# A change to a kernel

A Trainium2 kernel in raw Bass. Each change is traced through the code before it is run; then its result is given, and at the end why.

## The inputs

From the reference program:

~~~python
kernel_name = 'mk_decoder_postln_d4_seqx_r8_1b4884'
~~~

The reference program's inputs, by name, type and shape:

~~~text
x: float32 [128, 64, 128]
ctx_1024: float32 [128, 64, 128]
mask_BxS2_ik0: int32 [128, 64]
mask_Bx1xSxS2_bk0: bool [128, 1, 64, 64]
L0_attn_gate_w: float32 [128, 8]
L0_attn_gate_b: float32 [8]
L0_attn_w1: float32 [8, 128, 512]
L0_attn_b1: float32 [8, 512]
L0_attn_w2: float32 [8, 512, 128]
L0_attn_b2: float32 [8, 128]
L0_xattn_Wq: float32 [128, 128]
L0_xattn_bq: float32 [128]
L0_xattn_Wk: float32 [128, 128]
L0_xattn_bk: float32 [128]
L0_xattn_Wv: float32 [128, 128]
L0_xattn_bv: float32 [128]
L0_ffn_W1: float32 [512, 128]
L0_ffn_b1: float32 [512]
L0_ffn_W2: float32 [128, 512]
L0_ffn_b2: float32 [128]
L1_attn_Wq: float32 [128, 128]
L1_attn_Wk: float32 [128, 128]
L1_attn_Wv: float32 [128, 128]
L1_attn_Wo: float32 [128, 128]
L1_attn_lambda_q1: float32 [8]
L1_attn_lambda_k1: float32 [8]
L1_attn_lambda_q2: float32 [8]
L1_attn_lambda_k2: float32 [8]
L1_xattn_W_q: float32 [128, 128]
L1_xattn_W_k: float32 [128, 128]
L1_xattn_W_v: float32 [128, 128]
L1_xattn_b_v: float32 [128]
L1_xattn_W_o: float32 [128, 128]
L1_xattn_b_o: float32 [128]
L1_ffn_router_w: float32 [32, 128]
L1_ffn_router_b: float32 [32]
L1_ffn_weights1: float32 [32, 128, 32]
L1_ffn_bias1: float32 [32, 32]
L1_ffn_weights2: float32 [32, 32, 128]
L1_ffn_bias2: float32 [32, 128]
L2_attn_Wq: float32 [128, 128]
L2_attn_Wk: float32 [64, 128]
L2_attn_Wv: float32 [64, 128]
L2_attn_Wo: float32 [128, 128]
L2_attn_bo: float32 [128]
L2_xattn_q_w: float32 [128, 128]
L2_xattn_q_b: float32 [128]
L2_xattn_k_w: float32 [128, 128]
L2_xattn_k_b: float32 [128]
L2_xattn_v_w: float32 [128, 128]
L2_xattn_v_b: float32 [128]
L2_ffn_dw_kernel: float32 [128, 1, 3]
L2_ffn_dw_bias: float32 [128]
L2_ffn_pw_w: float32 [128, 128]
L2_ffn_pw_b: float32 [128]
L2_ffn_router_w: float32 [8, 128]
L2_ffn_router_b: float32 [8]
L2_ffn_expert_w: float32 [8, 128, 128]
L2_ffn_expert_b: float32 [8, 128]
L2_ffn_out_w: float32 [128, 128]
L2_ffn_out_b: float32 [128]
L2_ffn_norm_w: float32 [128]
L2_ffn_ff_down_w: float32 [32, 128]
L2_ffn_ff_down_b: float32 [32]
L2_ffn_ff_up_w: float32 [128, 32]
L2_ffn_ff_up_b: float32 [128]
L3_attn_W_qkva: float32 [384, 128]
L3_attn_gamma: float32 [128]
L3_xattn_Wq: float32 [128, 128]
L3_xattn_bq: float32 [128]
L3_xattn_Wk: float32 [128, 128]
L3_xattn_bk: float32 [128]
L3_xattn_Wv: float32 [128, 128]
L3_xattn_bv: float32 [128]
L3_xattn_Wo: float32 [128, 128]
L3_xattn_bo: float32 [128]
L3_ffn_wg: float32 [128, 8]
L3_ffn_W1: float32 [8, 128, 512]
L3_ffn_b1: float32 [8, 512]
L3_ffn_W2: float32 [8, 512, 128]
L3_ffn_b2: float32 [8, 128]
~~~

## The kernel

This version passes the check below. Parts that the changes do not touch are left out, as marked.

~~~python
import math
from contextlib import ExitStack
import numpy as np
import concourse.bass as bass
from concourse import mybir
N_SUBLAYERS = tuple(range(1, 13))
ALU = mybir.AluOpType
ACT = mybir.ActivationFunctionType
F32 = mybir.dt.float32
BF16 = mybir.dt.bfloat16
I32 = mybir.dt.int32
U8 = mybir.dt.uint8
# ... lines 13 to 16 left out
TILE = 128
TILES = TOKENS // TILE
CHUNK = 512
CHUNKS = TOKENS // CHUNK
PER = CHUNK // TILE
# ... lines 22 to 39 left out
    def shift(self, k):
        q, u = divmod(self.u + k, self.per)
        return Step(self.i + q if q else self.i, u, self.per)
# ... lines 43 to 48 left out
    def inside(self, count):
        return not isinstance(self.i, int) or 0 <= self.n < count
# ... lines 51 to 58 left out
def done(step, times=1, extra=0):
    return step.n * times + times + extra
def nth(step, per, m):
    return step.n * per + m
# ... lines 63 to 72 left out
def run_loop(eng, per, count, body, first=2, last=1):
# ... lines 74 to 80 left out
class Net:
# ... lines 82 to 90 left out
        self.headmask = sb("headmask", [128, 8])
# ... lines 92 to 100 left out
    def load_stream(self, sp, hold_for_clearing=False):
        rows = self.dram["x"].rearrange("(t p) d -> p t d", p=128)
        first = 0
# ... lines 104 to 110 left out
    def load_constants(self, sp):
        sp.dma_start(self.ident[:, :], self.dram["c_ident"]).then_inc(self.consts_loaded, 16)
        sp.dma_start(self.headmask[:, :], self.dram["c_headmask"]).then_inc(self.consts_loaded, 16)
# ... lines 114 to 122 left out
    def clear_slots(self, act, n):
        act.wait_ge(self.blank_set, 1)
        act.dma_start(self.dram["slot_x"][n].rearrange("(p a) d -> p (a d)", p=128).rearrange("p (a n) -> p a n", n=SLOT_TILE),
                      self.blank[:, :].rearrange("p (o n) -> p o n", o=1)
                      .to_broadcast([128, SLOT_TILES[n], SLOT_TILE])).then_inc(self.cleared[n], 16)
# ... lines 128 to 142 left out
class Tail:
    def __init__(self, net, sb, sem, final):
        self.net, self.final = net, final
# ... lines 146 to 154 left out
        self.moments = sem("ln_moments_done")
# ... lines 156 to 162 left out
    def sum_and_moments(self, dve, t, y, x):
# ... lines 164 to 171 left out
        dve.bn_aggr(self.mv[:, p, :], self.stats[:, p, :]).then_inc(self.moments, 1)
    def inverse_std(self, pool, t):
        p = t.u % 2
        pool.wait_ge(self.moments, done(t))
# ... lines 176 to 184 left out
    def normalise(self, dve, t):
        p = t.u % 2
        dve.wait_ge(self.rstd_done, done(t))
        if t.shift(-2).exists:
            dve.wait_ge(self.stored[t.shift(-2).u % 2], landed(t.shift(-2), self.stores))
        if not self.final:
            if t.shift(-2).exists:
                dve.wait_ge(self.xT_ready, done(t.shift(-2)))
        dve.tensor_scalar(self.xn[:, p, :], self.r[:, p, :], self.mv[:, p, 0:1], self.rstd[:, p, 0:1],
                          ALU.subtract, ALU.mult).then_inc(self.normed, 1)
# ... lines 195 to 201 left out
    def copy_transposed(self, act, t, bank):
        if self.final:
            return
        act.wait_ge(self.xT_ready, done(t))
        if t.shift(-2).exists:
            act.wait_ge(self.stored[t.shift(-2).u % 2], landed(t.shift(-2), self.stores))
        act.activation(self.xT[:, t.u % 2, :], bank, ACT.Copy).then_inc(self.xT_copied, 1)
# ... lines 209 to 222 left out
class Sublayer:
    def __init__(self, net, name):
        self.net, self.nc, self.ctx, self.name = net, net.nc, None, name
# ... lines 226 to 239 left out
    def sem(self, what):
        return self.net.semaphore(f"{self.name}_{what}")
# ... lines 242 to 249 left out
    def start_loads(self, eng):
        for dst, src in self.loads:
            with self.nc.allow_non_contiguous_dma(reason="weights, once"):
                eng.dma_start(dst, src).then_inc(self.weights, 16)
# ... lines 254 to 257 left out
        self.sub, self.net = sub, sub.net
# ... lines 259 to 275 left out
class ChunkTail:
    def __init__(self, sub, final, summed=None, on_act=False, in_place=0):
        self.net, self.final = sub.net, final
        self.in_place = 0 if final else in_place
        sb, sem = sub.sb, sub.sem
# ... lines 281 to 295 left out
        self.on_act = on_act
# ... lines 297 to 312 left out
    def moments(self, dve, c):
        p = c.u % 2
        dve.wait_ge(self.summed, done(c, self.sums))
        for k in range(PER):
            last = dve.bn_stats(self.stats[:, k, :], self.r[:, p, k, :])
        last.then_inc(self.stats_done, 1)
        dve.wait_ge(self.stats_done, done(c))
        hold(dve)
        for k in range(PER):
            last = dve.bn_aggr(self.mv[:, p, k, :], self.stats[:, k, :])
        last.then_inc(self.moments_done, 1)
# ... lines 324 to 340 left out
    def normalise_act(self, act, c):
        p = c.u % 2
        act.wait_ge(self.shift_done, done(c))
        if c.shift(-2).exists and self.home(c) is None:
            act.wait_ge(self.stored[c.shift(-2).u % 2], landed(c.shift(-2), self.stores))
        if not self.final and self.home(c) is None:
            if c.shift(-2).exists:
                act.wait_ge(self.xT_ready, done(c.shift(-2)))
        out = self.rows(c)
        for k in range(PER):
            last = act.activation(out[:, k, :], self.r[:, p, k, :], ACT.Identity, bias=self.shift[:, p, k:k + 1],
                                  scale=self.rstd[:, p, k:k + 1])
        last.then_inc(self.normed, 1)
    def normalise(self, dve, c):
        p = c.u % 2
        dve.wait_ge(self.rstd_done, done(c))
        if c.shift(-2).exists and self.home(c) is None:
            dve.wait_ge(self.stored[c.shift(-2).u % 2], landed(c.shift(-2), self.stores))
        if not self.final and self.home(c) is None:
            if c.shift(-2).exists:
                dve.wait_ge(self.xT_ready, done(c.shift(-2)))
        out = self.rows(c)
        for k in range(PER):
            last = dve.tensor_scalar(out[:, k, :], self.r[:, p, k, :], self.mv[:, p, k, 0:1],
                                     self.rstd[:, p, k:k + 1], ALU.subtract, ALU.mult)
        last.then_inc(self.normed, 1)
# ... lines 367 to 375 left out
    def copy_transposed(self, act, c, bank):
        if self.final:
            return
        act.wait_ge(self.xT_ready, done(c))
        if c.shift(-2).exists and self.home(c) is None:
            act.wait_ge(self.stored[c.shift(-2).u % 2], landed(c.shift(-2), self.stores))
        act.activation(self.columns(c), bank[:, :], ACT.Copy).then_inc(self.xT_copied, 1)
# ... lines 383 to 420 left out
class RowTail:
    def __init__(self, sub, final, on_act=False, n_early=None):
        self.net, self.final, self.on_act = sub.net, final, on_act
        sb, sem = sub.sb, sub.sem
# ... lines 425 to 440 left out
    def moments(self, dve, c):
        p = c % 2
        dve.wait_ge(self.summed, c + 1)
        for k in range(PER):
            last = dve.bn_stats(self.stats[:, p, k, :], self.r[:, p, k, :])
        last.then_inc(self.stats_done, 1)
        dve.wait_ge(self.stats_done, c + 1)
        for k in range(PER):
            last = dve.bn_aggr(self.mv[:, p, k, :], self.stats[:, p, k, :])
        last.then_inc(self.moments_done, 1)
# ... lines 451 to 477 left out
    def normalise_act(self, act, c):
        p = c % 2
        act.wait_ge(self.shift_done, c + 1)
        if self.final and c >= 2:
            act.wait_ge(self.stored[p], 16 * (c // 2))
        out = self.rows(c)
        for k in range(PER):
            last = act.activation(out[:, k, :], self.r[:, p, k, :], ACT.Identity, bias=self.shift[:, p, k:k + 1],
                                  scale=self.rstd[:, p, k:k + 1])
        last.then_inc(self.normed, 1)
    def rows(self, c):
        return self.xn[:, c % 2, :, :] if self.final else self.net.x_tok[:, PER * c:PER * c + PER, :]
    def normalise(self, dve, c):
        p = c % 2
        dve.wait_ge(self.rstd_done, c + 1)
        if self.final and c >= 2:
            dve.wait_ge(self.stored[p], 16 * (c // 2))
        out = self.rows(c)
        for k in range(PER):
            last = dve.tensor_scalar(out[:, k, :], self.r[:, p, k, :], self.mv[:, p, k, 0:1],
                                     self.rstd[:, p, k:k + 1], ALU.subtract, ALU.mult)
        last.then_inc(self.normed, 1)
# ... lines 500 to 508 left out
    def copy_transposed(self, act, c, bank):
        if self.final:
            return
        act.wait_ge(self.xT_ready, c + 1)
        act.activation(self.net.x_T[:, CHUNK * c:CHUNK * c + CHUNK], bank[:, :], ACT.Copy).then_inc(self.xT_copied, 1)
# ... lines 514 to 525 left out
def moe(net, final, name, gate_w, experts, gelu, gate_b=None, top=1, sizes=(TILES,), hand_over=False):
# ... lines 527 to 532 left out
    K, NT, J = max(sizes), max(NTS), sum(NTS)
# ... lines 534 to 545 left out
    before = sub.load([128, 128], dram["c_before"])
# ... lines 547 to 550 left out
    with ExitStack() as kept, ExitStack() as ctx:
# ... lines 552 to 555 left out
        tail = RowTail(sub, final, n_early=None if hand_over else 0)
        sub.ctx = ctx
        sb, sem, bank = sub.sb, sub.sem, sub.bank
# ... lines 559 to 564 left out
        best, first = sb("best", [128, K]), sb("first", [128, K])
# ... lines 566 to 610 left out
        late = [] if hand_over else held
# ... lines 612 to 639 left out
        with nc.Block() as block:
            @block.vector
            def _(dve):
# ... lines 643 to 645 left out
                def choose(part):
# ... lines 647 to 666 left out
                    dve.tensor_reduce(first[:, 0:n], ties[:, 0:n, :], AX_X, ALU.min).then_inc(steps, 1)
# ... lines 668 to 670 left out
                    dve.tensor_tensor(hot[:, 0, 0:n, :], over(place[:, :], n), narrow(first[:, 0:n]), ALU.is_equal).then_inc(steps, 1)
# ... lines 672 to 988 left out
        def late_vector(dve):
# ... lines 990 to 993 left out
            def normalise(c):
                m, half = divmod(c, 2)
                if half == 0 and m < len(held):
                    tail.normalise(dve, FIRST + m)
# ... lines 998 to 1013 left out
class Tile:
# ... lines 1015 to 1017 left out
    def shift(self, d):
        q, k = divmod(self.k + d, PER)
        return Tile(self.c.shift(q) if q else self.c, k)
# ... lines 1021 to 1023 left out
    def inside(self):
        return self.c.inside(CHUNKS)
    def nth(self, times=1, m=None):
        return nth(self.c, PER * times, self.k * times + (times if m is None else m))
def attention(net, final, name, wq, wk, wv, dv=HD, bq=None, bk=None, bv=None, wo=None, bo=None,
# ... lines 1029 to 1032 left out
    diff = lambdas is not None
    late = 1 if diff else 0
    V_AT = PER - VP if lambdas is not None else PER - 1 - VP
    sub = Sublayer(net, name)
    wq_s = sub.load([128, 128], wq)
    wk_s = sub.weight([128, 128])
# ... lines 1039 to 1046 left out
    bq_s = sub.load([128, 1], bq.rearrange(column, o=1)) if bq is not None else None
    bk_s = sub.load([128, 1], bk.rearrange(column, o=1)) if bk is not None else None
# ... lines 1049 to 1054 left out
        for dst, src in ((wqs_s, wq), (wks_s, wk)):
# ... lines 1056 to 1064 left out
    if diff:
        lam_in = sub.weight([128, 4, HD])
        for k, v in enumerate(lambdas):
            sub.loads.append((lam_in[:, k, :], v.rearrange("(o n) -> o n", o=1).to_broadcast([128, HD])))
    cT_first = sub.load([128, CHUNK], dram["ctx_T"][:, chunk_cols(0)]) if cross else net.x_T[:, chunk_cols(0)]
    mask_first = None
    if mask == "keys":
        mask_first = sub.weight([128, PER * TILE]).bitcast(I32).rearrange("p (t b s) -> p t b s", t=PER, b=2)
        rows = dram["mask_keys"].rearrange("(o t b) s -> o t b s", o=1, b=2)
        sub.loads.append((mask_first, rows[:, chunk_tiles(0), :, :].to_broadcast([128, PER, 2, S])))
# ... lines 1075 to 1080 left out
    with ExitStack() as ctx:
        sub.ctx = ctx
        sb, sem, bank = sub.sb, sub.sem, sub.bank
# ... lines 1084 to 1086 left out
        moving_mask = mask in ("keys", "full")
        if moving_mask:
            mask_in = sb("mask_in", [128, 2, PER, 2, S], I32 if mask == "keys" else U8)
        if diff:
# ... lines 1091 to 1096 left out
        q_T, k_T = sb("q_T", [128, 2, CHUNK]), sb("k_T", [128, 2, CHUNK])
        parts = sb("qk_parts", [128, 4, CHUNK]) if rope else None
        k_blocks = sb("k_blocks", [128, 2, 8, TILE])
# ... lines 1100 to 1106 left out
        if diff:
# ... lines 1108 to 1111 left out
        on_act = diff or mask == "keys"
        tail = ChunkTail(sub, final, on_act=on_act, in_place=2)
        score_bank = [[bank(f"scores{p}{g}") for g in range(2)] for p in range(2)]
        pT_bank, o_bank = bank("pT"), bank("o_ps")
        near, far = bank("near_ps"), bank("far_ps")
        loaded = [sem("operands_loaded_even"), sem("operands_loaded_odd")]
        rows_loaded = [sem("rows_loaded_even"), sem("rows_loaded_odd")]
        consts, masked, mask_made = sem("consts_ready"), sem("mask_ready"), sem("mask_made")
        q_ready, k_ready, v_ready = sem("q_ready"), sem("k_ready"), sem("v_ready")
# ... lines 1121 to 1126 stand in the diff
        recip_done, pairs_done, o_ready = sem("recip_done"), sem("pairs_done"), sem("output_ready")
        squared, ms_done, ms_eps_done, rms_done = sem("squared"), sem("ms_done"), sem("ms_eps_done"), sem("rms_done")
        o_normed = sem("output_normed")
        oT_ready, oT_copied, y_ready = sem("oT_ready"), sem("oT_copied"), sem("y_ready")
        biased, lam_steps, set_up = sem("residual_biased"), sem("lambda_steps"), sem("set_up")
        end = Step(CHUNKS // 2, 0, 2)
        first = Tile(first_chunks()[0], 0)
        last = Tile(last_chunk(), PER - 1)
        n_loads = 1 + cross + {"keys": 1, "full": 2}.get(mask, 0)
        QK = 2 if rope else 1
        def operands_landed(c):
            return landed(c, n_loads) - (16 * n_loads if c.u % 2 == 0 else 0)
        def moving_x(c):
            return net.x_T[:, chunk_cols(0)] if c is first.c else xT_in[:, c.u % 2, :]
        def moving_c(c):
            return cT_first if c is first.c else cT_in[:, c.u % 2, :]
        def chunk_turns(eng, body):
# ... lines 1144 to 1146 left out
            run_loop(eng, 2, CHUNKS, turn, first=2, last=1)
        with nc.Block() as block:
            @block.sync
            def _(sp):
                net.first_weights(sp)
                def load_operands(c):
# ... lines 1153 to 1162 left out
                    if mask == "keys":
                        rows = dram["mask_keys"].rearrange("(o t b) s -> o t b s", o=1, b=2)
                        sp.dma_start(mask_in[:, p, :, :, :], rows[:, bass.ds(c.n * PER, PER), :, :].to_broadcast([128, PER, 2, S]))\
# ... lines 1166 to 1184 left out
                load_operands(first.c.shift(1))
# ... lines 1186 to 1191 left out
                tail.all_stored(sp)
            @block.tensor
            def _(pe):
# ... lines 1195 to 1200 stand in the diff
                        if c.shift(-1).exists:
                            pe.wait_ge(v_copied, done(c.shift(-1), 2 * VP))
                        if c.shift(-4 - late).inside(CHUNKS) and not final and not rope:
# ... lines 1204 to 1206 left out
                    pe.matmul(near[:, :], (wq_s, wqs_s if rope else None)[n][:, :], moving_x(c), start=True, stop=True)\
                        .then_inc(q_ready, 1)
                    if n == 0:
                        if c.shift(-3 - late).inside(CHUNKS) and wo is not None:
                            pe.wait_ge(tail.summed, done(c.shift(-3 - late)))
                        if c.shift(-1).exists:
                            pe.wait_ge(k_copied, done(c.shift(-1)))
                    pe.matmul(far[:, :], (wk_s, wks_s if rope else None)[n][:, :], moving_c(c), start=True, stop=True)\
                        .then_inc(k_ready, 1)
                def project_values(c, n):
                    p = c.u % 2
                    dst = far if rope and n == 0 else near
                    if rope:
# ... lines 1220 to 1222 left out
                        elif n and c.shift(-2 - late).inside(CHUNKS):
                            pe.wait_ge(oT_copied, done(c.shift(-2 - late)))
                    else:
                        pe.wait_ge(q_copied, done(c))
                        if wo is not None and c.shift(-2 - late).inside(CHUNKS):
                            pe.wait_ge(oT_copied, done(c.shift(-2 - late)))
                    per = PER // VP
                    for m in range(2 * per):
                        s = 2 * per * n + m
                        for r in range(2):
                            got = pe.matmul(dst[64 * r:64 * r + 64, 8 * dv * m:8 * dv * m + 8 * dv],
# ... lines 1234 to 1240 stand in the diff
                    if t.shift(-2).exists:
                        pe.wait_ge(shifted, t.shift(-2).nth(2, 2))
                    hold(pe)
                    for g in range(2) if mask else ():
                        lane = slice(64 * g, 64 * g + 64)
                        for b in range(2):
                            if mask == "alibi":
                                m = mask_b[lane, 512 * g:512 * g + 512]
                            elif moving_mask:
# ... lines 1250 to 1254 left out
                    for g in range(2):
                        for b in range(2):
                            seq = slice(TILE * t.k + S * b, TILE * t.k + S * b + S)
                            got = pe.matmul(score_bank[t.p][g][S * b:S * b + S, :],
                                            q_T[64 * g:64 * g + 64, t.c.u % 2, seq],
                                            k_blocks[64 * g:64 * g + 64, t.p, :, S * b:S * b + S],
                                            start=not mask, stop=True)
                        got.then_inc(scored[g], 1)
                def turn(t, g):
                    pe.wait_ge(exped, t.nth(2, g + 1))
                    if g:
                        pe.wait_ge(turned_copied, t.nth(2, 1))
                    elif t.shift(-1).exists:
                        pe.wait_ge(turned_copied, t.shift(-1).nth(2))
# ... lines 1269 to 1273 left out
                def mix_values(t):
                    pe.wait_ge(turned_copied, t.nth(2))
                    pe.wait_ge(v_copied, done(t.c, 2 * VP))
                    if t.shift(-1).exists:
                        pe.wait_ge(pairs_done if diff else o_ready, t.shift(-1).nth())
# ... lines 1279 to 1284 left out
                def turn_output(c):
                    if diff:
                        pe.wait_ge(o_normed, done(c))
                    else:
                        pe.wait_ge(o_ready, done(c, PER))
                    if c.shift(2 + late).inside(CHUNKS):
                        if rope:
# ... lines 1292 to 1297 stand in the diff
                        got = pe.transpose(near[:, TILE * k:TILE * k + TILE], o_heads[:, c.u % 2, k, :], net.ident[:, :])
                    got.then_inc(oT_ready, 1)
                def output(c):
                    pe.wait_ge(oT_copied, done(c))
                    if c.shift(2 + late).inside(CHUNKS):
                        if rope:
                            pe.wait_ge(v_copied, nth(c.shift(2 + late), 2 * VP, 2))
                        else:
                            pe.wait_ge(k_copied, done(c.shift(2)))
                    else:
                        pe.wait_ge(tail.summed, done(c.shift(-1)))
                    for k in range(PER):
                        got = pe.matmul(far[:, D * k:D * k + D], o_T[:, TILE * k:TILE * k + TILE], wo_s[:, :],
                                        start=True, stop=True)
                    got.then_inc(y_ready, 1)
# ... lines 1313 to 1318 stand in the diff
                def body(c):
                    for k in range(PER):
                        t = Tile(c, k)
                        if t.shift(1).inside():
# ... lines 1323 to 1332 left out
                        if k == 3 and rope and c.shift(-2 - late).inside(CHUNKS):
                            turn_rows(c.shift(-2 - late))
# ... lines 1335 to 1337 left out
                        if k == 3 and not rope and c.shift(-2 - late).inside(CHUNKS):
                            turn_rows(c.shift(-2 - late))
                for n in range(QK):
                    project(first.c, n)
                for n in range(VP):
                    project_values(first.c, n)
                if mask:
                    pe.wait_ge(consts, 1 if moving_mask else 2)
                scores(first)
                chunk_turns(pe, body)
                mix_values(last)
                for n in range(late + 1):
# ... lines 1350 to 1357 stand in the diff
                if diff:
                    act.wait_ge(lam_steps, 2)
# ... lines 1360 to 1371 stand in the diff
                            act.activation(dst[:, p, :], src[:, :], ACT.Identity, bias=b[:, 0:1]).then_inc(copied, 1)
                def copy_values(c, n):
                    per = PER // VP
                    src = far if rope and n == 0 else near
                    act.wait_ge(v_ready, nth(c, VP, n + 1))
                    if c.shift(-2).exists:
                        act.wait_ge(mixed, done(c.shift(-2), PER))
                    for r in range(2):
                        half = slice(64 * r, 64 * r + 64)
                        act.activation(v_blocks[half, c.u % 2, per * n:per * n + per, :, :, V1 * r:V1 * r + dv]
                                       .rearrange("p t b k d -> p (t b) k d"),
                                       src[half, :].rearrange("p (s k d) -> p s k d", k=8, d=dv), ACT.Copy)\
                            .then_inc(v_copied, 1)
                def copy_turned(t, g):
                    act.wait_ge(turned, t.nth(2, g + 1))
                    if t.shift(-2).exists:
                        act.wait_ge(mixed, t.shift(-2).nth())
                    act.activation(probs_T[:, t.p, 4 * g:4 * g + 4, :].rearrange("p k t -> p (k t)"), pT_bank[:, :], ACT.Copy)\
                        .then_inc(turned_copied, 1)
                def exponentials(t, g):
                    act.wait_ge(shifted, t.nth(2, g + 1))
# ... lines 1393 to 1399 left out
                def copy_output(c):
# ... lines 1401 to 1403 left out
                    if bv_s is not None:
                        act.activation(o_T[:, :], near[:, :], ACT.Identity, bias=bv_s[:, 0:1]).then_inc(oT_copied, 1)
                    else:
                        act.activation(o_T[:, :], near[:, :], ACT.Copy).then_inc(oT_copied, 1)
                def body(c):
                    for k in range(PER):
# ... lines 1410 to 1413 left out
                        if k == 0 and not rope and c.shift(1).inside(CHUNKS):
                            copy_projected(c.shift(1))
                        if k == 1 and diff and c.shift(-1).inside(CHUNKS):
# ... lines 1417 to 1419 left out
                        if k == 3 and rope and c.shift(-2 - late).inside(CHUNKS):
                            tail.copy_transposed(act, c.shift(-2 - late), near)
# ... lines 1422 to 1426 left out
                        if k == 2 and on_act and c.shift(-2 - late).inside(CHUNKS):
                            tail.normalise_act(act, c.shift(-2 - late))
                        if k == 3 and not rope and c.shift(-2 - late).inside(CHUNKS):
                            tail.copy_transposed(act, c.shift(-2 - late), near)
                if not rope:
                    copy_projected(first.c)
                act.wait_ge(set_up, 3)
                for n in range(VP):
                    copy_values(first.c, n)
                for g in range(2):
                    exponentials(first, g)
                chunk_turns(act, body)
                if diff:
                    square_output(last.c)
# ... lines 1441 to 1452 stand in the diff
                if mask:
                    dve.tensor_copy(ident_b[:, :], net.ident[:, :]).then_inc(consts, 1)
                    if not moving_mask:
                        got = mask_b[:, :] if mask == "alibi" else mask_b[:, 0, 0, 0, :]
                        dve.tensor_copy(got, mask_f[:, :]).then_inc(consts, 1)
                if diff:
# ... lines 1459 to 1469 left out
                def rope_products(c, n):
                    for j, (ready, src) in enumerate(((q_ready, near), (k_ready, far))):
                        dve.wait_ge(ready, nth(c, QK, n + 1))
                        if c.shift(-1).exists:
                            dve.wait_ge(k_copied, done(c.shift(-1)))
                        a = 2 * n + j
                        dve.tensor_tensor(parts[:, a, :].rearrange("p (b s) -> p b s", s=S),
                                          src[:, :].rearrange("p (b s) -> p b s", s=S), over(table[:, a, :], CHUNK // S),
                                          ALU.mult).then_inc(rope_mult, 1)
                def shift_scores(t):
                    for g in range(2):
                        heads = slice(8 * g, 8 * g + 8)
                        dve.wait_ge(scored[g], t.nth())
                        src = score_bank[t.p][g][:, :].rearrange("p (h j) -> p h j", h=8)
                        dve.tensor_reduce(maxima[:, t.p, heads], src, AX_X, ALU.max).then_inc(max_done, 1)
                        dve.wait_ge(max_done, t.nth(2, g + 1))
                        if t.shift(-2).exists:
                            dve.wait_ge(turned, t.shift(-2).nth(2, g + 1))
                        dve.tensor_tensor(probs[:, t.p, heads, :], src,
                                          maxima[:, t.p, heads].rearrange("p (h o) -> p h o", o=1).to_broadcast([128, 8, S]),
                                          ALU.subtract).then_inc(shifted, 1)
                def heads_output(t):
                    dve.wait_ge(mixed, t.nth())
                    if diff:
                        o_ps = o_bank[:, 0:HEADS * V1].rearrange("p (h d) -> p h d", h=HEADS)
                        dve.reciprocal(recip[:, :], o_ps[:, :, dv:dv + 1].rearrange("p h o -> p (h o)")).then_inc(recip_done, 1)
                        dve.wait_ge(recip_done, t.nth())
                        per_head = recip[:, :].rearrange("p (h o) -> p h o", o=1).to_broadcast([128, HEADS, dv])
                        if t.shift(-1).exists:
                            dve.wait_ge(o_ready, t.shift(-1).nth())
                        dve.tensor_tensor(o_pairs[:, :, :], o_ps[:, :, 0:dv], per_head, ALU.mult).then_inc(pairs_done, 1)
                        dve.wait_ge(pairs_done, t.nth())
# ... lines 1502 to 1510 left out
                    dve.wait_ge(recip_done, t.nth())
# ... lines 1512 to 1517 left out
                    per_head = recip[:, :].rearrange("p (h o) -> p h o", o=1).to_broadcast([128, HEADS, dv])
# ... lines 1519 to 1527 left out
                def residual(c):
                    p = c.u % 2
                    if wo is not None:
                        dve.wait_ge(y_ready, done(c))
                    else:
                        dve.wait_ge(o_ready, done(c, PER))
                    if row is not None:
                        dve.wait_ge(biased, done(c))
                    else:
                        dve.wait_ge(rows_loaded[p], landed(c))
                    if c.shift(-2).exists:
                        dve.wait_ge(tail.normed, done(c.shift(-2)))
                    y = per_tile(far[:, :]) if wo is not None else o_heads[:, p, :, :]
                    dve.tensor_tensor(tail.r[:, p, :, :], y, x_res[:, p, :, :], ALU.add).then_inc(tail.summed, 1)
                def body(c):
                    for k in range(PER):
                        t = Tile(c, k)
                        if k == 0 and c.shift(-2 - late).inside(CHUNKS):
                            residual(c.shift(-2 - late))
                        if k == 1 and c.shift(-2 - late).inside(CHUNKS):
                            tail.moments(dve, c.shift(-2 - late))
# ... lines 1549 to 1552 left out
                        if k < QK and rope and c.shift(1).inside(CHUNKS):
                            rope_products(c.shift(1), k)
                        if k == 2 and diff and c.shift(-1).inside(CHUNKS):
                            mean_squares(c.shift(-1))
                        if k == 2 and not on_act and c.shift(-2 - late).inside(CHUNKS):
                            tail.normalise(dve, c.shift(-2 - late))
# ... lines 1559 to 1575 stand in the diff
                pool.memset(flat, 0.0).then_inc(set_up, 1)
                pool.wait_ge(set_up, 1)
                pool.memset(flat[0:64, :, dv:dv + 1], 1.0).then_inc(set_up, 1)
                pool.wait_ge(set_up, 2)
                pool.memset(flat[64:128, :, 2 * dv + 1:2 * dv + 2], 1.0).then_inc(set_up, 1)
                pool.wait_ge(set_up, 3)
                if diff:
                    pool.memset(minus_half[:, :], -0.5).then_inc(mask_made, 1)
                    pool.wait_ge(mask_made, 1)
                def make_mask(c):
                    p = c.u % 2
                    got = mask_first if c is first.c else mask_in[:, p, :, :, :]
                    if c is not first.c:
# ... lines 1589 to 1593 left out
                    if mask == "keys":
# ... lines 1595 to 1599 left out
                def add_rope(c, first_tile):
# ... lines 1601 to 1608 left out
                    pool.tensor_tensor(k_T[:, p, cols], parts[:, 1, cols], parts[:, 3, cols], ALU.add)\
                        .then_inc(k_first if first_tile else k_copied, 1)
                    pool.tensor_tensor(q_T[:, p, cols], parts[:, 0, cols], parts[:, 2, cols], ALU.add)\
                        .then_inc(q_first if first_tile else q_copied, 1)
                def spread_keys(t):
                    pool.wait_ge(k_first if rope and t.k == 0 else k_copied, done(t.c))
                    hold(pool)
                    if t.shift(-2).exists:
                        pool.wait_ge(scored[1], t.shift(-2).nth())
                        hold(pool)
                    lanes = net.headmask[:, :].rearrange("p (h o) -> p h o", o=1)
                    keys = k_T[:, t.c.u % 2, TILE * t.k:TILE * t.k + TILE].rearrange("p (o s) -> p o s", o=1)
                    pool.tensor_tensor(k_blocks[:, t.p, :, :], keys.to_broadcast([128, 8, TILE]),
                                       lanes.to_broadcast([128, 8, TILE]), ALU.mult).then_inc(spread, 1)
# ... lines 1623 to 1630 left out
                def inverse_rms(c, h):
                    keep = (1.0 - LAMBDA_INIT) ** 2
                    half = slice(16 * h, 16 * h + 16)
                    if h == 0:
                        pool.wait_ge(ms_done, done(c))
                        hold(pool)
                        if c.shift(-1).exists:
                            pool.wait_ge(rms_done, done(c.shift(-1), 2))
                            hold(pool)
                        pool.tensor_scalar(ms_eps[:, :], ms[:, :], 1.0 / (dv * keep), 1e-5 / keep, ALU.mult, ALU.add)\
                            .then_inc(ms_eps_done, 1)
                        pool.wait_ge(ms_eps_done, done(c))
                        hold(pool)
                        if c.shift(-1).exists:
                            pool.wait_ge(o_normed, done(c.shift(-1)))
                            hold(pool)
                    pool.tensor_tensor(rms_inv[:, half], ms_eps[:, half], minus_half[:, half], ALU.pow).then_inc(rms_done, 1)
                def normalise_heads(c):
                    pool.wait_ge(rms_done, done(c, 2))
                    hold(pool)
                    if c.shift(-2).exists:
                        pool.wait_ge(oT_ready, done(c.shift(-2)))
                        hold(pool)
                    pool.tensor_tensor(o_heads[:, c.u % 2, :, :].rearrange("p t (k d) -> p (t k) d", k=8),
                                       o_diff[:, c.u % 2, :, :].rearrange("p t (k d) -> p (t k) d", k=8),
                                       spread_last(rms_inv[:, :], dv), ALU.mult).then_inc(o_normed, 1)
                def body(c):
                    for k in range(PER):
                        t = Tile(c, k)
                        if k == 2 and c.shift(1).inside(CHUNKS):
                            if moving_mask:
                                make_mask(c.shift(1))
                            if rope:
                                add_rope(c.shift(1), True)
                        if t.shift(2).inside():
                            spread_keys(t.shift(2))
                        if k == 2 and rope and c.shift(1).inside(CHUNKS):
                            add_rope(c.shift(1), False)
                        if k == 3 and diff and c.shift(-1).inside(CHUNKS):
                            inverse_rms(c.shift(-1), 0)
                        if k == 0 and diff and c.shift(-2).inside(CHUNKS):
                            inverse_rms(c.shift(-2), 1)
                        if k == 1 and diff and c.shift(-2).inside(CHUNKS):
                            normalise_heads(c.shift(-2))
                        if k == 1 and c.shift(-2 - late).inside(CHUNKS):
                            tail.inverse_std(pool, c.shift(-2 - late))
                        if k == 3 and row is not None and c.shift(-late).inside(CHUNKS):
                            bias_residual(c.shift(-late))
                if moving_mask:
                    sub.await_weights(pool)
# ... lines 1681 to 1688 stand in the diff
                if late and row is not None:
                    bias_residual(last.c)
# ... lines 1691 to 1701 stand in the diff
def chunk_tiles(c):
    return slice(PER * c, PER * c + PER)
def staged(stages, ahead, behind):
    for i in range(-ahead, CHUNKS + behind):
# ... lines 1706 to 1712 left out
class Late:
    def __init__(self, tail, first, vector, tensor, scalar, gpsimd):
        self.tail, self.first = tail, first
        self.vector, self.tensor, self.scalar, self.gpsimd = vector, tensor, scalar, gpsimd
    def copied_by(self, step):
        return self.first + min(CHUNKS - self.first, max(0, (step + 1) // 2))
class Flow:
    def __init__(self, sub, tail, vector, sync, tensor, scalar, gpsimd, part):
        self.sub, self.tail, self.part = sub, tail, part
# ... lines 1722 to 1724 left out
def chained(net, sublayers, offset, giver=None):
# ... lines 1726 to 1730 left out
    late = next(giver) if giver else None
# ... lines 1732 to 1739 left out
    def joined(first, second):
        return first + [(lag + offset, stage) for lag, stage in second]
# ... lines 1742 to 1773 left out
def single_head(net, final, name):
# ... lines 1775 to 1782 left out
    before = yield
    with ExitStack() as ctx:
        sub.ctx = ctx
        sb, sem, bank = sub.sb, sub.sem, sub.bank
        CTX, V = 3, 4
        cT = sb("cT_in", [128, CTX, CHUNK])
        qk = [sb("q_T", [128, 2, CHUNK]), sb("k_T", [128, 2, CHUNK])]
# ... lines 1790 to 1795 left out
        tail = RowTail(sub, final, on_act=True)
# ... lines 1797 to 1800 left out
        q_copied, v_copied = sem("q_and_k_copied"), sem("v_copied")
# ... lines 1802 to 1810 left out
        def tensor(pe):
            sub.await_weights(pe)
            def project(c):
# ... lines 1814 to 1816 left out
                if c >= 1:
                    pe.wait_ge(q_copied, 2 * c)
# ... lines 1819 to 1827 left out
            def scores(c):
                pe.wait_ge(q_copied, 2 * c + 2)
# ... lines 1830 to 1859 left out
        def scalar(act):
            sub.await_weights(act)
            act.wait_ge(cleared, 1)
            def copy_projected(c):
# ... lines 1864 to 1866 left out
                for r in range(2):
                    act.activation(qk[r][:, c % 2, :], qk_bank[r][:, :], ACT.Identity, bias=b_s[r][:, 0:1])\
                        .then_inc(q_copied, 1)
# ... lines 1870 to 1891 left out
        def vector(dve):
            sub.await_weights(dve)
            def shift(c):
                got = score_bank[:, 0:PER * S].rearrange("p (k s) -> p k s", k=PER)
                dve.wait_ge(scored, c + 1)
                dve.tensor_reduce(maxima[:, :], got, AX_X, ALU.max).then_inc(max_done, 1)
                dve.wait_ge(max_done, c + 1)
                if c >= 2:
                    dve.wait_ge(exped, 2 * c - 2)
                dve.tensor_tensor(shifted[:, c % 2, :, :], got, spread_last(maxima[:, :], S), ALU.subtract)\
                    .then_inc(shift_done, 1)
# ... lines 1903 to 1911 left out
            def residual(c):
                p = c % 2
                dve.wait_ge(recip_done, c + 1)
                dve.wait_ge(mixed, c + 1)
                dve.wait_ge(biased, c + 1)
                if c >= 2:
                    dve.wait_ge(tail.normed, c - 1)
                for k in range(PER):
                    last = dve.scalar_tensor_tensor(tail.r[:, p, k, :], o_bank[:, D * k:D * k + D], recip[:, p, k:k + 1],
                                                    x_res[:, p, k, :], ALU.mult, ALU.add)
                last.then_inc(tail.summed, 1)
                tail.moments(dve, c)
# ... lines 1924 to 1939 left out
def ternary_ffn(net, final, name):
# ... lines 1941 to 1947 left out
    before = yield
    with ExitStack() as ctx:
        sub.ctx = ctx
        sb, sem, bank = sub.sb, sub.sem, sub.bank
# ... lines 1952 to 1956 left out
        tail = RowTail(sub, final)
# ... lines 1958 to 1969 left out
        def tensor(pe):
# ... lines 1971 to 1975 left out
            def hidden(c):
                if c == 0:
                    pe.wait_ge(tern_ready, 1)
                if before:
                    pe.wait_ge(before.tail.xT_copied, c + 1)
                    if c == 0:
                        pe.wait_ge(before.part["q_copied"], 2 * CHUNKS)
# ... lines 1983 to 2022 left out
        def vector(dve):
# ... lines 2024 to 2051 left out
            def residual(c):
                p = c % 2
                dve.wait_ge(y_ready, c + 1)
                dve.wait_ge(biased, c + 1)
                if c >= 2:
                    dve.wait_ge(tail.normed, c - 1)
                dve.tensor_tensor(tail.r[:, p, :, :], per_tile(y_bank[p][:, :]), x_res[:, p, :, :], ALU.add)\
                    .then_inc(tail.summed, 1)
                tail.moments(dve, c)
# ... lines 2061 to 2073 left out
def gated_scan(net, final, name):
# ... lines 2075 to 2078 left out
    before = yield
    with ExitStack() as ctx:
        sub.ctx = ctx
        sb, sem, bank = sub.sb, sub.sem, sub.bank
# ... lines 2083 to 2087 left out
        tail = RowTail(sub, final, on_act=True)
# ... lines 2089 to 2103 left out
        def tensor(pe):
            def turn_rows(c):
                if before and c == 0:
                    pe.wait_ge(before.part["pw_done"], CHUNKS)
                pe.wait_ge(scaled, c + 1)
                if c >= 1:
                    pe.wait_ge(xs_copied, c)
                for k in range(PER):
                    last = pe.transpose(xs_bank[:, TILE * k:TILE * k + TILE], xs[:, c % 2, k, :], net.ident[:, :])
                last.then_inc(xs_turned, 1)
# ... lines 2114 to 2170 left out
        def vector(dve):
# ... lines 2172 to 2192 left out
            def residual(c):
                p = c % 2
                dve.wait_ge(y_ready, c + 1)
                if c >= 2:
                    dve.wait_ge(tail.normed, c - 1)
                dve.tensor_tensor(tail.r[:, p, :, :], per_tile(y_bank[:, :]), net.x_tok[:, chunk_tiles(c), :], ALU.add)\
                    .then_inc(tail.summed, 1)
                tail.moments(dve, c)
# ... lines 2201 to 2217 left out
def moe_small(net, final, name, w_up, w_down):
    nc, dram = net.nc, net.dram
    E, H, PARTS = 32, 32, 2
    K = TILES // PARTS
# ... lines 2222 to 2232 left out
    before = sub.load([128, 128], dram["c_before"])
# ... lines 2234 to 2237 left out
    with ExitStack() as ctx:
        sub.ctx = ctx
        sb, sem, bank = sub.sb, sub.sem, sub.bank
        wide = [128, K, E]
        logits, ties, hot = sb("logits", wide), sb("ties", wide), sb("hot", wide)
        best, first = sb("best", [128, K]), sb("first", [128, K])
# ... lines 2244 to 2257 left out
        tail = RowTail(sub, final, n_early=PC)
# ... lines 2259 to 2277 left out
        late = list(range(PC, CHUNKS))
# ... lines 2279 to 2543 left out
def conv_moe(net, final, name):
    nc, dram = net.nc, net.dram
    E, K, HID = EXPERTS, 3, 32
# ... lines 2547 to 2570 left out
    before = yield
    with ExitStack() as ctx:
        sub.ctx = ctx
        sb, sem, bank = sub.sb, sub.sem, sub.bank
# ... lines 2575 to 2593 left out
        tail = RowTail(sub, final)
# ... lines 2595 to 2609 left out
        def vector(dve):
# ... lines 2611 to 2689 left out
            def residual(c):
                p = c % 2
                dve.wait_ge(up_ready, c + 1)
                dve.wait_ge(hx_done, c + 1)
                if c >= 2:
                    dve.wait_ge(tail.normed, c - 1)
                dve.tensor_tensor(tail.r[:, p, :, :], per_tile(up_bank[:, :]), hx[:, p, :, :], ALU.add)\
                    .then_inc(tail.summed, 1)
                tail.moments(dve, c)
# ... lines 2699 to 2809 left out
        def scalar(act):
# ... lines 2811 to 2850 left out
            def normalise(c):
                p = c % 2
                act.wait_ge(shift_done, c + 1)
                if final and c >= 2:
                    act.wait_ge(tail.stored[p], 16 * (c // 2))
                out = tail.rows(c)
                for k in range(PER):
                    last = act.activation(out[:, k, :], tail.r[:, p, k, :], ACT.Identity, bias=shift_by[:, p, k:k + 1],
                                          scale=tail.rstd[:, p, k:k + 1])
                last.then_inc(tail.normed, 1)
# ... lines 2861 to 2955 left out
        net = Net(nc, ctx, dram)
# ... lines 2957 to 3057 left out
        elif name in _TRANSPOSED:
# ... lines 3059 to 3091 left out
~~~

## The check

Each version is built for the chip and then run in the instruction-level simulator with its race detector on. The run must end, and the outputs must be finite and agree with the reference within bounds. A version can fail by a data race, a semaphore race, a deadlock, NaN or inf, wrong values, a read of memory that it has not written, or a refusal by the build. The simulator fills memory that was never written with NaN and refuses most reads of bytes that still belong to an earlier tile. The race detector takes semaphore waits and drains, with what follows from them, as order. Queue order serves between TensorE's matmuls and transposes, except in the row-tile case below; on another engine it does not order a compute instruction's write after an earlier compute instruction's read, whatever the distance. It also counts as data races, when nothing orders them, two engines on one PSUM bank and 32-partition quadrant, reads included; two matmuls from different row tiles of one tiling mode into one bank and quadrant; and two Pool instructions in which different Q7 cores both read or both write the same 16 partitions, the cores being counted from each operand's start partition. A wait on an engine's compute instruction covers its earlier compute instructions. Most reads of SBUF or PSUM bytes last written under another tensor's name are refused, padding included.

## Change 1, to the kernel above

~~~diff
--- before.py
+++ after.py
@@ -1121,6 +1121,7 @@
         q_copied, k_copied, v_copied = sem("q_copied"), sem("k_copied"), sem("v_copied")
         rope_mult = sem("rope_multiplied")
         q_first, k_first = sem("first_tile_q_ready"), sem("first_tile_k_ready")
+        first_spread, BY_DVE = sem("first_keys_spread"), 0 if rope else 1
         spread, scored = sem("keys_spread"), [sem("scores0_ready"), sem("scores1_ready")]
         max_done, shifted, exped = sem("max_done"), sem("scores_shifted"), sem("probs_ready")
         turned, turned_copied, mixed = sem("probs_turned"), sem("probs_T_copied"), sem("values_mixed")
@@ -1195,6 +1196,10 @@
                 sub.await_weights(pe)
                 def project(c, n):
                     p = c.u % 2
+                    if c is first.c and not rope:
+                        pe.matmul(far[:, :], wk_s[:, :], moving_c(c), start=True, stop=True).then_inc(k_ready, 1)
+                        pe.matmul(near[:, :], wq_s[:, :], moving_x(c), start=True, stop=True).then_inc(q_ready, 1)
+                        return
                     if n == 0:
                         if c is not first.c:
                             pe.wait_ge(loaded[p], operands_landed(c))
@@ -1234,7 +1239,10 @@
                                             moving_c(c)[:, S * s:S * s + S], wv_s[:, r, :], start=True, stop=True)
                     got.then_inc(v_ready, 1)
                 def scores(t):
-                    pe.wait_ge(spread, t.nth())
+                    if t is first and BY_DVE:
+                        pe.wait_ge(first_spread, 1)
+                    else:
+                        pe.wait_ge(spread, t.nth() - BY_DVE)
                     pe.wait_ge(q_first if rope and t.k == 0 else q_copied, done(t.c))
                     if moving_mask:
                         pe.wait_ge(masked, done(t.c))
@@ -1292,6 +1300,8 @@
                             pe.wait_ge(rope_mult, done(c.shift(2 + late), 4))
                         else:
                             pe.wait_ge(q_copied, done(c.shift(2)))
+                    elif diff and not c.shift(1).inside(CHUNKS):
+                        pe.wait_ge(oT_copied, done(c.shift(-1)))
                     elif not final:
                         pe.wait_ge(tail.xT_copied, done(c.shift(-2)))
                     for k in range(PER):
@@ -1313,6 +1323,8 @@
                 def turn_rows(c):
                     if c.shift(3 + late).inside(CHUNKS) and not rope:
                         pe.wait_ge(v_copied, done(c.shift(3), 2 * VP))
+                    elif diff:
+                        pe.wait_ge(oT_copied, done(c.shift(1) if c.shift(4).inside(CHUNKS) else last.c))
                     elif wo is not None:
                         pe.wait_ge(oT_copied, done(c.shift(1) if c.shift(1).inside(CHUNKS) else c))
                     tail.transpose(pe, c, near)
@@ -1350,8 +1362,8 @@
                     if wo is not None:
                         turn_output(last.c.shift(n - late))
                         output(last.c.shift(n - late))
+                for n in range(late + 2):
                     turn_rows(last.c.shift(n - late - 1))
-                turn_rows(last.c)
             @block.scalar
             def _(act):
                 sub.await_weights(act)
@@ -1360,12 +1372,13 @@
                     act.activation(lam_exp[:, :], lam_sum[:, :], ACT.Exp).then_inc(lam_steps, 1)
                 def copy_projected(c):
                     p = c.u % 2
-                    for ready, copied, dst, src, b in ((q_ready, q_copied, q_T, near, bq_s), (k_ready, k_copied, k_T, far, bk_s)):
+                    made = [(q_ready, q_copied, q_T, near, bq_s), (k_ready, k_copied, k_T, far, bk_s)]
+                    for ready, copied, dst, src, b in reversed(made) if c is first.c else made:
                         act.wait_ge(ready, done(c))
                         if ready is q_ready and c.shift(-2).exists:
                             act.wait_ge(scored[1], done(c.shift(-2), PER))
                         if ready is k_ready and c.shift(-2).exists:
-                            act.wait_ge(spread, done(c.shift(-2), PER))
+                            act.wait_ge(spread, done(c.shift(-2), PER, -BY_DVE))
                         if b is None:
                             act.activation(dst[:, p, :], src[:, :], ACT.Copy).then_inc(copied, 1)
                         else:
@@ -1441,12 +1454,10 @@
                 for n in range(late + 1):
                     if wo is not None:
                         copy_output(last.c.shift(n - late))
+                for n in range(late + 2):
                     if on_act:
                         tail.normalise_act(act, last.c.shift(n - late - 1))
                     tail.copy_transposed(act, last.c.shift(n - late - 1), near)
-                if on_act:
-                    tail.normalise_act(act, last.c)
-                tail.copy_transposed(act, last.c, near)
             @block.vector
             def _(dve):
                 sub.await_weights(dve)
@@ -1559,17 +1570,29 @@
                 if rope:
                     for n in range(QK):
                         rope_products(first.c, n)
+                else:
+                    dve.wait_ge(k_copied, done(first.c))
+                    lanes = net.headmask[:, :].rearrange("p (h o) -> p h o", o=1)
+                    keys = k_T[:, 0, 0:TILE].rearrange("p (o s) -> p o s", o=1)
+                    dve.tensor_tensor(k_blocks[:, 0, :, :], keys.to_broadcast([128, 8, TILE]),
+                                      lanes.to_broadcast([128, 8, TILE]), ALU.mult).then_inc(first_spread, 1)
                 shift_scores(first)
                 chunk_turns(dve, body)
+                if not diff:
+                    residual(last.c.shift(-1))
+                    tail.moments(dve, last.c.shift(-1))
                 heads_output(last)
                 if diff:
                     mean_squares(last.c)
-                for n in range(2 + late):
-                    c = last.c.shift(n - 1 - late)
-                    residual(c)
-                    tail.moments(dve, c)
-                    if not on_act:
-                        tail.normalise(dve, c)
+                    for n in range(2):
+                        residual(last.c.shift(n - 2))
+                        tail.moments(dve, last.c.shift(n - 2))
+                elif not on_act:
+                    tail.normalise(dve, last.c.shift(-1))
+                residual(last.c)
+                tail.moments(dve, last.c)
+                if not on_act:
+                    tail.normalise(dve, last.c)
             @block.gpsimd
             def _(pool):
                 flat = v_blocks[:, :, :, :, :, :].rearrange("p a t b k w -> p (a t b k) w")
@@ -1681,8 +1704,8 @@
                     make_mask(first.c)
                 if rope:
                     add_rope(first.c, True)
-                spread_keys(first)
                 if rope:
+                    spread_keys(first)
                     add_rope(first.c, False)
                 spread_keys(first.shift(1))
                 chunk_turns(pool, body)
@@ -1691,11 +1714,10 @@
                 if diff:
                     inverse_rms(last.c.shift(-1), 1)
                     normalise_heads(last.c.shift(-1))
+                    for h in range(2):
+                        inverse_rms(last.c, h)
+                    normalise_heads(last.c)
                 for n in range(2 + late):
-                    if diff and n == 1:
-                        for h in range(2):
-                            inverse_rms(last.c, h)
-                        normalise_heads(last.c)
                     tail.inverse_std(pool, last.c.shift(n - 1 - late))
 def chunk_cols(c):
     return slice(CHUNK * c, CHUNK * c + CHUNK)
~~~

### Trace

1. The hunks in order.
   - Semaphores: adds `first_spread`, and `BY_DVE` = 0 with rope, 1 without.
   - `project`: a first-chunk path without rope, `far` (k) before `near` (q).
   - `scores`: waits `first_spread` for the first tile, otherwise `spread` less `BY_DVE`.
   - `turn_output`: a new `elif diff` wait on `oT_copied` before writing bank `near`.
   - `turn_rows`: a new `elif diff` wait on `oT_copied`.
   - PE epilogue: every remaining `turn_output`/`output` first, then every `turn_rows`.
   - `copy_projected`: k before q for the first chunk; the `spread` count is lowered.
   - ACT epilogue: all `copy_output` first, then the normalise and transposed copies.
   - DVE: the first key spread into `k_blocks[:, 0]`, and a reordered epilogue.
   - Pool: the first `spread_keys` only with rope; the diff head steps come before every `inverse_std`.

2. First projection without rope. PE writes `far` with `.then_inc(k_ready, 1)`, then `near` with `.then_inc(q_ready, 1)`. ACT now runs `reversed(made)`: k waits `k_ready` >= 1 and reads `far`, then q waits `q_ready` >= 1 and reads `near`. `project_values(first.c, n)` writes `near` without rope, after `pe.wait_ge(q_copied, done(c))`, that is 1. The order agrees on both engines. The waits skipped by the early return depend on `c is not first.c` or earlier chunks, as far as printed. `QK` is 1 without rope, so there is only one call.

3. Does DVE read written bytes in its new spread? It waits `k_copied` >= 1, so `k_T[:, 0, :]` is written. `net.headmask` arrives by DMA on `consts_loaded`; the lines of `await_weights` are left out. ACT calls `sub.await_weights(act)` before its k copy, and Pool's spread depended on the same `k_copied`; DVE calls `sub.await_weights(dve)` as well. The operands are SBUF tensors over all 128 partitions, legal on VectorE, starting in one quadrant. Nothing printed goes against it.

4. Counts of `spread` without rope. Pool now starts at tile 1, so tile m brings `spread` to m. `scores` for tile m waits `t.nth() - BY_DVE` = m + 1 - 1 = m. `first` is the only object that satisfies `t is first`, since `shift` makes new Tiles. Chunk 2's k copy over `k_T` slot 0 waits 0*4 + 4 - 1 = 3, which covers tiles 1 to 3. Is the DVE read of tile 0 covered too? Pool's tile 2 waits `scored[1]` >= 1, and PE scored tile 0 only after `first_spread`. `spread` >= 3 includes tile 2, so the read is ordered. The same chain orders Pool's rewrite of `k_blocks[:, 0]`.

5. DVE epilogue without diff. `residual(last-1)` waits `y_ready` or `o_ready` of last-1, neither of which needs `heads_output(last)`: the epilogue only outputs chunk last, so the earlier output is in the body. It also waits `normed` of last-3, finished in the body. `stats` is one buffer; `moments(c)` waits `summed`, raised by a DVE instruction after the previous `bn_aggr`, and that wait covers the earlier read.

6. Epilogue with diff (`late` = 1), assuming every engine reaches it. PE takes outputs last-1 and last, then rows last-2, last-1, last. Pool takes head normalisations last-1 and last, then `inverse_std` for last-2 to last. ACT copies both outputs, then normalises three chunks. `output(last-1)` waits `summed` of last-2 and `output(last)` waits `summed` of last-1; DVE supplies these from `residual(last-2)` and `residual(last-1)`. `residual(last)` waits `normed` of last-2, which ACT reaches after `copy_output(last)`. That copy needs `turn_output(last)`, not `residual(last)`. There is no cycle inside the epilogue.

7. `turn_output` with diff. For c = last, `c.shift(3)` is outside, and `not c.shift(1).inside(CHUNKS)` is true, so PE waits `oT_copied` of last-1, whose transposes PE has issued. For c = last-1, `c.shift(1)` is last, inside; the branch falls to `xT_copied` of last-3 when not final. That needs `turn_rows(last-3)`, which belongs to the body of chunk last.

8. What does that body call wait for? The body has `if k == 3 and rope and c.shift(-2 - late).inside(CHUNKS)` and the same for not rope; either way, with c = last and `late` = 1, it calls `turn_rows(last-3)`. Write last = CHUNKS-1, so the argument is CHUNKS-4. The first test, `c.shift(3 + late).inside(CHUNKS)`, is `c.shift(4)` = CHUNKS, and `inside` requires `0 <= self.n < count`: false. The branch `elif diff` follows. Its choice `c.shift(1) if c.shift(4).inside(CHUNKS) else last.c` tests CHUNKS < CHUNKS again: false. So the wait is `oT_copied` >= `done(last.c)` = CHUNKS.

9. Can `oT_copied` reach CHUNKS while PE stands there? `copy_output` raises it once per chunk. For the last chunk it needs the transposes of `turn_output(last.c)`, which raise `oT_ready`. The PE epilogue calls `turn_output(last.c.shift(n - late))` for n = 0, 1, that is last-1 and last, after `chunk_turns(pe, body)` and `mix_values(last)`. Both come later on the same PE queue than the blocked wait. At most CHUNKS-2 copies can have been made, with outputs up to last-2 issued by the body. The count stays two short.

10. Might the symbolic form of `inside` rescue it? It returns true when `i` is not an int. The epilogue handles exactly the chunks the body omits, and guards such as `c.shift(1).inside(CHUNKS)` in the body must be false for chunk last, so the last trip has to carry an integer index; `run_loop` is asked for `last=1`, though its lines are left out. The old branch waited `c.shift(1)` = last-2 here, already output, so the threshold is what changed. For middle trips, such as argument 2 with a large CHUNKS, `c.shift(4)` is inside and the wait is for chunk 3 (or `v_copied` without rope), which is met.

11. Consequences on the other engines. DVE's `heads_output(last)` needs `mixed` from `mix_values(last)`, after the blocked wait, and ACT's `copy_transposed` of last-3 waits `xT_ready`, which PE raises in the blocked call's transposes when the sublayer is not final. If it is final, PE still executes the wait, since it precedes `tail.transpose`. No other engine can raise `oT_copied` without PE. The call that instantiates diff is left out; the code for `lambdas` is present throughout, and the branch is reached in any sublayer that passes them.

12. Weighing. The key spread, its reduced counts and the reordered epilogues close. The wait in `turn_rows(last-3)` does not: it asks for the last output copy from inside the last body, before PE has issued the transposes behind that copy. It is met on every schedule in a diff sublayer, and no race or wrong value comes before it on the printed lines. The forecast is a deadlock with PE waiting on `oT_copied`.

Verdict before the run: it deadlocks (chance of passing: 6 in 100).

### Result

The version deadlocked.

~~~text
DeadlockException: Deadlock detected!
simulate(): machine quiescent with 6 timeline(s) still parked — deadlock:
  Core 0: ACT waits for PE, PE waits for ACT.
  The program has branches, so an instruction said to be still to come may never run.
  Core 0: ACT is stuck at I-12268 (EventSemaphore, just before kernel.py:382): diff_ln_out_transposed (Sem130) is 12 and must be >= 13. PE I-11619 (Matmult, kernel.py:374) would add 1, but comes 4 instructions after I-11615, where PE is stuck; 3 more instructions would add to it.
  Core 0: PE is stuck at I-11615 (EventSemaphore, just before kernel.py:374): diff_oT_copied (Sem171) is 14 and must be >= 16. ACT I-12278 (Activation, kernel.py:1420) would add 1, but comes 7 instructions after I-12268, where ACT is stuck; 1 more instruction would add to it.
  Core 0: DVE is stuck at I-13213 (Reciprocal, kernel.py:1506): diff_values_mixed (Sem161) is 63 and must be >= 64. PE I-11644 (Matmult, kernel.py:1289) would add 1, but comes 26 instructions after I-11615, where PE is stuck.
  Core 0: SP is stuck at I-43376 (FusedRegOps, just before kernel.py:396): diff_ln_out_T_copied (Sem131) is 12 and must be >= 13. ACT I-12269 (Activation, kernel.py:382) would add 1, but comes 1 instruction after I-12268, where ACT is stuck; 3 more instructions would add to it.
  Core 0: PL is stuck at I-13731 (RegisterAlu, just before kernel.py:1663): diff_ms_done (Sem166) is 15 and must be >= 16. DVE I-13223 (TensorReduce, kernel.py:1537) would add 1, but comes 7 instructions after I-13213, where DVE is stuck.
~~~

## Trying a fix

Steps 8 and 9 found this fault. PE's line is theirs: `diff_oT_copied` is 14 and must be 16, so CHUNKS is 16 and the call is `turn_rows(last-3)`. Copies through chunk 13 are the 14. ACT's 12 of 13 on `diff_ln_out_transposed` is that call's missing transpose.

~~~diff
--- before.py
+++ after.py
@@ -1325,5 +1325,5 @@
                         pe.wait_ge(v_copied, done(c.shift(3), 2 * VP))
                     elif diff:
-                        pe.wait_ge(oT_copied, done(c.shift(1) if c.shift(4).inside(CHUNKS) else last.c))
+                        pe.wait_ge(oT_copied, done(c.shift(1) if c.shift(3).inside(CHUNKS) else last.c))
                     elif wo is not None:
                         pe.wait_ge(oT_copied, done(c.shift(1) if c.shift(1).inside(CHUNKS) else c))
~~~

With `c.shift(3)`, chunk 12 waits for 14 copies, already made. Chunks 13 to 15, turned after both epilogue outputs, still wait for 16, so `near` stays ordered against the last output copy. Earlier chunks keep their counts. A second fault may have been hidden in the reordered epilogues, most likely in left-out waits of `tail.transpose` or the stores, but the printed waits close without a cycle. Chance of passing: 86 in 100.

The patched version passed the check.

The pass confirms that the stuck wait was the fault and that no second one lay behind it for the check; the patched version was not run on a chip. The patch cures the fault: for chunk 12 the guard now selects the copy of chunk 13, the last one before it in bank `near`. The epilogue order, the early key spread and the later waits for the last copy stay, so nothing of the change is given up.

## Why change 1 failed

A wait can be met only if the work behind its count does not itself lie behind the wait in the same engine's queue. The rule follows from in-order issue in the code, and the message shows the circle. Before the change, `turn_rows` in the last body trip took `c.shift(1)`, a chunk already output. A chip would hang too: the Trainium skill's page on debugging hangs names unsatisfiable semaphore waits as a cause.

The trace in hindsight. The forecast was right, and steps 8 and 9 decided it.

Step 10 rested on an inference, because the lines of `run_loop` are left out, and step 11 noted that the call passing `lambdas` is left out. The first result settles both: the `diff` sublayer runs, and the stuck wait has the threshold of the last chunk. The pass of the patched version bears out, for the simulator, the epilogue order of step 6, and the spread counts of step 4 as far as a sublayer without rope runs, since the calls are left out.

To carry over. When a wait in a software-pipelined body picks a later chunk's count near the end of the loop, put the last body trip's chunk into the guard and check that the waiting engine has already issued its own part of the work behind that count. A fallback to the last chunk suits only calls placed after that engine's part of that chunk's work.
